# A change to a kernel

A Trainium2 kernel in raw Bass. Each change is traced through the code before it is run; then its result is given, and at the end why.

## The inputs

The reference program's inputs, by name, type and shape:

~~~text
L0_attn_hidden_states: float32 [2, 512, 512]
L0_attn_in_proj_w: float32 [18560, 512]
L0_attn_conv_w: float32 [10240, 1, 4]
L0_attn_conv_b: float32 [10240]
L0_attn_dt_bias: float32 [128]
L0_attn_A_log: float32 [128]
L0_attn_D: float32 [128]
L0_attn_norm_weight: float32 [8192]
L0_attn_out_proj_w: float32 [512, 8192]
L0_ffn_W: float32 [512, 512]
L0_ffn_b: float32 [512]
L0_ffn_A: float32 [64, 512]
L0_ffn_B: float32 [512, 64]
L0_ffn_gate_w: float32 [4, 512]
L0_ffn_gate_b: float32 [4]
~~~

## The kernel

This version passes the check below. Parts that the changes do not touch are left out, as marked.

~~~python
from contextlib import ExitStack
import numpy as np
import concourse.bass as bass
from concourse import mybir
F32 = mybir.dt.float32
F32R = mybir.dt.float32r
U16 = mybir.dt.uint16
ALU = mybir.AluOpType
ACT = mybir.ActivationFunctionType
AXX = mybir.AxisListType.X
P = 128
NB, L, HID = 2, 512, 512
HEADS, HD, STATE, GROUPS, TAPS = 128, 64, 128, 8, 4
# ... lines 14 to 16 left out
NJ = L // P
NS = NJ - 1
STEPS = INTER // P
PER_GROUP = STEPS // GROUPS
# ... lines 21 to 25 left out
UNITS = 2 * GROUPS + STEPS
# ... lines 27 to 53 left out
def mixer_kernel(nc, x, w_step, w_bc, w_dtag, w_out, par, headpar, w_ffn, w_b, b_ffn, b_gate, out):
    with ExitStack() as ctx:
# ... lines 56 to 59 left out
        cs_dram = nc.dram_tensor("cs_rows", [NB, HEADS, L], F32, kind="Internal").ap()
        ec_dram = nc.dram_tensor("ec_rows", [NB, HEADS, L], F32, kind="Internal").ap()
        low_parts = nc.dram_tensor("low_parts", [STEPS, P, 2 * KT * P], F32, kind="Internal").ap()
# ... lines 63 to 77 left out
        btok = sb("btok", [P, GROUPS, NS, P])
        cs_tok = sb("cs_tok", [P, NJ, HEADS])
        dt_tok = sb("dt_tok", [P, NJ, HEADS])
        dd_tok = sb("dd_tok", [P, NS, HEADS])
        cd_bc = sb("cd_bc", [P, NS - 1, HEADS])
        acc = sb("acc", [P, NB, NJ, HID])
# ... lines 84 to 90 left out
        ec_row = sb("ec_row", [P, 2, NS * P])
# ... lines 92 to 95 left out
        xd = sb("xd", [P, NS, P])
        S = sb("S", [P, NS, P])
        yo = sb("yo", [P, NS * P])
# ... lines 99 to 136 left out
        bh, bg, bt, by = bank("bh"), bank("bg"), bank("bt"), bank("by")
        bank_b, bank_c, bank_t, bank_s = (bh, bt), (bg, by), (bh, bg), (bh, bt)
        v_bc, p_m, a_lo, p_lo, p_um = (sem(n) for n in ("v_bc", "p_m", "a_lo", "p_lo", "p_um"))
# ... lines 140 to 152 left out
        a_tap, a_th, a_tg, a_rl, a_ex, a_s1, a_xh, a_sq, a_wh, a_wn, a_woh, a_bt = (sem(n) for n in (
            "a_tap", "a_th", "a_tg", "a_rl", "a_ex", "a_s1", "a_xh", "a_sq", "a_wh", "a_wn", "a_woh", "a_bt"))
        p_wl, p_wol, p_xl, p_sqa, p_rr = (sem(n) for n in ("p_wl", "p_wol", "p_xl", "p_sqa", "p_rr"))
        v_tap, v_h2, v_x, v_xd, v_m, v_s, v_y1, v_off, v_add, v_xg, v_sg, v_g, v_ms, v_acc = (sem(n) for n in (
            "v_tap", "v_h2", "v_x", "v_xd", "v_m", "v_s", "v_y1", "v_off", "v_add", "v_xg", "v_sg", "v_g", "v_ms",
            "v_acc"))
        t_b, t_c, t_gm, t_bt, t_hs, t_g, t_t, t_st, t_d, t_off, t_out, t_ss = (sem(n) for n in (
            "t_b", "t_c", "t_gm", "t_bt", "t_hs", "t_g", "t_t", "t_st", "t_d", "t_off", "t_out", "t_ss"))
        def did(n, per=1, k=None):
            return n * per + (CR + (per if k is None else k))
        def landed(n):
            return 16 * (n // 2 + 1)
        def squares(b, m):
            return CR + (b * STEPS + m + 1) - (b * STEPS + m) // PER_GROUP - 1
# ... lines 167 to 169 left out
        def has(m):
            return 0 <= m < STEPS
        def by_dma(b, m):
            return 1 <= m < STEPS - 1
# ... lines 174 to 177 left out
        def wait_turned(eng, b, m):
            if m < 0:
                b, m = b - 1, m + STEPS
            if b >= 0:
                if by_dma(b, m):
# ... lines 183 to 185 left out
        def bank_y(b, m):
            return bh if b + 1 == NB and m == STEPS - 1 else by
# ... lines 188 to 195 left out
        def step(b, m):
            return b * LOADS + 1 + GROUPS + m
# ... lines 198 to 207 left out
        def _(sp):
# ... lines 209 to 227 left out
            def keep_low(m):
                sp.wait_ge(p_wl, did(step(0, m)))
                sp.dma_start(low_parts[m], wl[:, step(0, m) % 2, :].bitcast(F32)).then_inc(st_low[m % 2], 16)
            def load_low(m):
# ... lines 232 to 236 left out
                sp.dma_start(wl[:, step(1, m) % 2, :].bitcast(F32), low_parts[m]).then_inc(ld_low[m % 2], 16)
# ... lines 238 to 255 left out
            for b in range(NB):
# ... lines 257 to 274 left out
                for m in range(-2, STEPS):
                    n = b * STEPS + m
                    if by_dma(b, m - 1):
# ... lines 278 to 281 left out
                    if m + 2 < STEPS or b + 1 < NB:
                        load(step(b, m + 2))
                    if b == 0 and has(m):
                        keep_low(m)
                    if b == 1 and has(m + 1):
                        load_low(m + 1)
                    if has(m):
                        sp.wait_ge(p_wol, did(n - 2))
                        sp.dma_start(raw_o[:, m % 2, :], w_out[m]).then_inc(ld_rawo[m % 2], 16)
                    if has(m + 1):
# ... lines 292 to 295 left out
                    if has(m):
                        sp.wait_ge(v_off, did(n - 2))
                        for h in range(2):
                            sp.dma_start(ec_row[HD * h:HD * (h + 1), m % 2, :],
                                         ec_dram[b, 2 * m + h:2 * m + h + 1, P:L].broadcast_to([HD, NS * P])) \
# ... lines 301 to 304 left out
        def _(act):
            start(act, (a_half, a_dr, a_tap, a_th, a_tg, a_rl, a_ex, a_s1, a_xh, a_sq, a_wh, a_wn, a_woh, a_bt))
# ... lines 307 to 311 left out
            def last_tap(un, u, src):
                act.wait_ge(v_h2, did(un - 2))
                act.activation(cv[:, u, :], src[:, :], ACT.Identity, bias=par_sb[:, un % UNITS, TAPS:TAPS + 1],
                               scale=par_sb[:, un % UNITS, TAPS - 1:TAPS]).then_inc(a_tap, 1)
            def tanh_conv(n, u, dst):
                act.wait_ge(v_tap, did(n, 3))
                act.activation(dst[:, :], cv[:, u, :], ACT.Tanh, scale=0.5).then_inc(a_th, 1)
            def first_tap(b, g, u, src):
                un = b * UNITS + 2 * g + u
                if g != 1:
                    act.wait_ge(v_h2, did(un - 2 if g == 0 else un - 4))
                elif u == 0:
                    act.wait_ge(p_sqa, squares(b - 1, STEPS - 1))
                else:
                    act.wait_ge(t_ss, did(b * GROUPS - 1))
                act.activation(conv_bc(g, u)[:, :], src[:, :], ACT.Identity, bias=par_sb[:, un % UNITS, TAPS:TAPS + 1],
                               scale=par_sb[:, un % UNITS, TAPS - 1:TAPS]).then_inc(a_tap, 1)
            def tanh_bc(b, g, u, dst):
                act.wait_ge(v_bc, did(bc_unit(b, g, u), 3))
                act.activation(dst[:, :], conv_bc(g, u)[:, :], ACT.Tanh, scale=0.5).then_inc(a_th, 1)
# ... lines 332 to 350 left out
            def drain(g):
                act.wait_ge(p_rr, did(g))
                act.wait_ge(t_out, did(g * PER_GROUP + (PER_GROUP - 1)))
                act.wait_ge(p_acc, did(g - 1, ACT_BLOCKS))
                act.wait_ge(p_lo, g // GROUPS + 1)
# ... lines 356 to 363 left out
            def take_b(b, g):
                act.wait_ge(t_bt, did(b * GROUPS + g))
                act.activation(btok[:, g], bo[3][:, 0:NS * P].rearrange("p (c k) -> p c k", c=NS),
                               ACT.Copy).then_inc(a_bt, 1)
            for b in range(NB):
# ... lines 369 to 378 left out
                act.activation(ag[:, :, :].rearrange("p j c -> p (j c)"), by[:, 0:NJ * AG], ACT.Copy).then_inc(pa, 1)
# ... lines 380 to 384 left out
                for g in range(GROUPS):
# ... lines 386 to 394 left out
                    if g == 0:
                        act.wait_ge(pe_, b * PRO_PE + PE_UT)
                        act.activation(uT, by[:, :], ACT.Copy).then_inc(pa, 1)
# ... lines 398 to 400 left out
                    if g == 2:
                        act.wait_ge(pv, b * PRO_DVE + PRO_DVE_CS)
                        act.activation(ecT, csT, ACT.Exp).then_inc(pa, 1)
                        for c in range(NS):
# ... lines 405 to 412 left out
                    if g == 5:
                        act.wait_ge(pe_, b * PRO_PE + PE_TABD)
                        act.activation(dd_tok[:, :, :], bo[0][:, 0:NS * P].rearrange("p (j h) -> p j h", j=NS), ACT.Copy)
                        act.activation(cd_bc[:, :, :], bo[1][:, 0:(NS - 1) * P].rearrange("p (j h) -> p j h", j=NS - 1),
# ... lines 417 to 419 left out
                for m in range(-2, STEPS + 2):
                    n, un, u = b * STEPS + m, b * UNITS + 2 * GROUPS + m, m % 2
                    mine, other = bank_s[u], bank_s[1 - u]
# ... lines 423 to 427 left out
                    def first_state():
                        act.wait_ge(t_st, did(n - 1))
                        act.wait_ge(t_off, did(n - 2))
                        act.activation(S[:, 0, :], other[:, 0:P], ACT.Copy).then_inc(a_s1, 1)
                    early_split = m > 1 and by_dma(b, m) and (m - 2) % PER_GROUP and (has(m + 2) or b + 1 < NB)
                    def weights_and_state():
# ... lines 434 to 441 left out
                        if early_split:
                            act.wait_ge(t_g, did(n))
                            split_hi(step(b, m + 2))
# ... lines 445 to 449 left out
                    if has(m - 2):
                        act.wait_ge(v_xg, did(n - 2))
                        act.wait_ge(t_out, did(n - 4))
                        act.activation(xh[:, u, :], xg[:, u, :], ACT.Copy).then_inc(a_xh, 1)
                    ended = has(m - 2) and m > 2 and (m - 2) % PER_GROUP == 0
                    if ended and not by_dma(b, m):
                        drain((n - 2) // PER_GROUP - 1)
# ... lines 457 to 459 left out
                    if has(m):
                        act.wait_ge(t_hs, did(n))
                        last_tap(un, u, mine)
                        if ended and by_dma(b, m):
                            drain((n - 2) // PER_GROUP - 1)
                        if m == 0:
                            take_b(b, GROUPS - 2)
                    if has(m - 2):
                        if (m - 2) % PER_GROUP == 0:
                            act.wait_ge(t_ss, did((n - 2) // PER_GROUP - 1))
                            act.activation(sqa[:, :], xg[:, u, :], ACT.Square).then_inc(a_sq, 1)
                        else:
                            act.wait_ge(p_sqa, squares(b, m - 3))
                            act.activation(sq[:, :], xg[:, u, :], ACT.Square).then_inc(a_sq, 1)
                    if has(m):
# ... lines 475 to 477 left out
                        if m < 2:
                            tanh_conv(n, u, mine)
                        act.wait_ge(t_g, did(n))
                        act.wait_ge(v_sg, did(n - 1))
                        if by_dma(b, m - 1):
                            act.wait_ge(ld_turn[turn(b, m - 1) % 2], landed(turn(b, m - 1)))
                        act.activation(tg[:, :], bg[:, :], ACT.Tanh, scale=0.5).then_inc(a_tg, 1)
                        if m >= 2:
                            tanh_conv(n, u, mine)
                    if has(m - 1) and not ahead:
# ... lines 488 to 490 left out
                    if by_dma(b, m):
                        act.wait_ge(v_h2, did(un))
                        act.wait_ge(v_sg, did(n))
# ... lines 494 to 496 left out
                    if has(m):
# ... lines 498 to 502 left out
                    if has(m) and not early_split and (has(m + 2) or b + 1 < NB):
                        act.wait_ge(t_g, did(n))
                        split_hi(step(b, m + 2))
# ... lines 506 to 510 left out
        def _(pool):
            start(pool, (p_tok, p_acc, p_wl, p_wol, p_xl, p_sqa, p_rr))
# ... lines 513 to 540 left out
            def rms(g):
                pool.wait_ge(v_ms, did(g))
# ... lines 543 to 553 left out
                    j = DVE_BLOCKS + i
                    pool.wait_ge(a_dr, did(g, ACT_BLOCKS, i + 1))
                    for cols in pieces(HID):
                        e = pool.tensor_tensor(acc[:, b, j, cols], acc[:, b, j, cols], part[:, i, cols], ALU.add)
                    e.then_inc(p_acc, 1)
            def masked_inputs(b):
                pool.wait_ge(pv, b * PRO_DVE + PRO_DVE_MSK)
                for n, (lo, hi) in enumerate(zip((0, *RANKS), RANKS)):
                    e = pool.tensor_tensor(um.rearrange("p j (r c) -> p j r c", r=2)[:, :, :, lo:hi],
                                           ag[:, :, lo:hi].unsqueeze(2).broadcast_to([P, NJ, 2, hi - lo]),
                                           msk[:, n, :].unsqueeze(2).unsqueeze(3).broadcast_to([P, NJ, 2, hi - lo]),
                                           ALU.mult)
                e.then_inc(p_um, 1)
            def add_ffn(b):
                for i in range(ACT_BLOCKS):
                    pool.wait_ge(a_lo, b * ACT_BLOCKS + i + 1)
                    for cols in pieces(HID):
                        e = pool.tensor_tensor(acc[:, b, DVE_BLOCKS + i, cols], acc[:, b, DVE_BLOCKS + i, cols],
                                               part[:, i, cols], ALU.add)
                e.then_inc(p_lo, 1)
            def add_bias(b, j):
                if j == 0:
                    pool.wait_ge(ld_wb, 48)
                    pool.wait_ge(pv, b * PRO_DVE + PRO_DVE_LORA)
                for cols in pieces(HID):
                    e = pool.tensor_tensor(acc[:, b, j, cols], acc[:, b, j, cols], b_row[:, cols], ALU.add)
                if j == NJ - 1:
                    e.then_inc(pp, 1)
            def inverse_dev(b):
                for h in range(2):
                    pool.wait_ge(pv, b * PRO_DVE + PRO_DVE_VAR1 * (h + 1))
                    pool.tensor_tensor(rstd[:, 2 * h:2 * h + 2], ve[:, 2 * h:2 * h + 2], minus_half[:, 0:2], ALU.pow) \
                        .then_inc(pp, 1)
            for b in range(NB):
                if b == 0:
                    inverse_dev(0)
                    split_lo(dtag(0))
                    split_lo(bc(0, 0))
                    split_ffn_lo(0, 0)
                split_ffn_lo(b, 1)
                if b == 0:
                    scale_consts()
                if b > 0:
                    rms(b * GROUPS - 1)
                split_lo(bc(b, 1))
                if b > 0:
                    add_drained(b - 1, b * GROUPS - 1, range(ACT_BLOCKS))
                masked_inputs(b)
                for g in range(2, GROUPS):
# ... lines 603 to 608 stand in the diff
                        pool.wait_ge(a_ex, did(n - 1))
                        pool.wait_ge(v_g, did(b * GROUPS + min(m - 1, GROUPS - 1)))
                        for cols in pieces(L):
                            e = pool.tensor_tensor(mt[:, 1 - u, 1, cols], mt[:, 1 - u, 1, cols],
                                                   gt[:, (m - 1) % GROUPS, cols], ALU.mult)
                        e.then_inc(p_m, 1)
                    if by_dma(b, m - 1):
                        q = turn(b, m - 1)
                        pool.wait_ge(ld_turn[q % 2], landed(q))
                        pool.wait_ge(t_d, did(n - 2))
                        to = xt[:, :, :].bitcast(U16).rearrange("p j (c two) -> p two j c", two=2)
                        for half in range(2):
                            e = pool.tensor_copy(to[:, half], turned[:, NJ * half:NJ * (half + 1), :])
                        e.then_inc(p_tok, 1)
                    if m == STEPS - 4 and b + 1 < NB:
                        inverse_dev(b + 1)
                    if m == STEPS + 1 and b + 1 < NB:
                        split_ffn_lo(b + 1, 0)
                    if has(m - 2) and (b + 1 < NB or has(m - 1)):
                        pool.wait_ge(a_xh, did(n - 2))
# ... lines 629 to 631 left out
                        e.then_inc(p_xl, 1)
                        if (m - 2) % PER_GROUP:
                            pool.wait_ge(a_sq, did(n - 2))
                            pool.wait_ge(p_sqa, squares(b, m - 3))
                            for cols in pieces(L):
                                e = pool.tensor_tensor(sqa[:, cols], sqa[:, cols], sq[:, cols], ALU.add)
                            e.then_inc(p_sqa, 1)
                    if m >= -1 and b == 0 and (has(m + 1) or (m < STEPS + 1 and b + 1 < NB)):
                        split_lo(step(b, m + 1))
                    if b + 1 == NB and has(m - 2) and m > 2 and (m - 2) % PER_GROUP == 0:
                        add_drained(b, (n - 2) // PER_GROUP - 1, range(ACT_BLOCKS))
                    if has(m - 1):
                        pool.wait_ge(a_woh, did(n - 1))
                        for cols in pieces(HID):
                            e = pool.tensor_tensor(wol[:, 1 - u, cols], raw_o[:, 1 - u, cols],
                                                   woh[:, 1 - u, cols].bitcast(F32), ALU.subtract)
                        e.then_inc(p_wol, 1)
                    if has(m) and has(m - 2) and (m - 2) % PER_GROUP == PER_GROUP - 1:
                        rms((n - 2) // PER_GROUP)
                    if b + 1 < NB and has(m - 2) and m > 2 and (m - 2) % PER_GROUP == 0:
# ... lines 652 to 659 stand in the diff
                e = pool.tensor_tensor(acc[:, NB - 1, 0, cols], acc[:, NB - 1, 0, cols], part[:, 0, cols], ALU.add)
            e.then_inc(p_acc, 1)
        @block.tensor
        def _(pe):
            start(pe, (t_b, t_c, t_gm, t_bt, t_hs, t_g, t_t, t_st, t_d, t_off, t_out, t_ss))
            pe.wait_ge(const_ok, CONST)
            def warm(count):
                for i in range(count):
                    pe.matmul(by[:, chunk(i % NJ)], ident[:, :], ident[:, :], start=True, stop=True)
            warm(12)
            def three(dst, lhs, rhs, stop=True):
                pairs = [(lhs[a], rhs[c]) for a, c in ((0, 0), (0, 1), (1, 0))]
                for n, (a, c) in enumerate(pairs):
                    for k in range(KT):
                        mm = pe.matmul(dst, a(k), c(k), start=(n == 0 and k == 0),
                                       stop=(stop and n == 2 and k == KT - 1))
                return mm
            def weights(w, u, kind):
# ... lines 678 to 685 stand in the diff
                        if b == 1 and m >= 0:
                            pe.wait_ge(ld_low[m % 2], landed(m))
                        else:
                            pe.wait_ge(p_wl, did(n))
                    for k in range(KT):
                        mm = pe.matmul(dst[:, :], weights(w, n % 2, kind)(k), t[:, b, k, :], start=(i == 0 and k == 0),
                                       stop=(i == 2 and k == KT - 1))
                return mm
            def turn_tokens(b, j):
                pe.wait_ge(pv, b * PRO_DVE + (PRO_DVE_VAR + j + 1 if b == 0 or j < 2 else PRO_DVE_XN + j - 1))
                for k in range(KT):
                    mm = pe.transpose(bank_x(b, j)[:, chunk(k)], xn[:, j, chunk(k)], ident[:, :])
                mm.then_inc(pe_, 1)
            def project_dt(b):
                pe.wait_ge(pa, b * PRO_ACT + ACT_XT)
                if b > 0:
                    pe.wait_ge(pv, b * PRO_DVE + PRO_DVE_XN + NJ - 1)
                pe.wait_ge(a_wh, did(dtag(b)))
                for n, (w, t) in enumerate(((wh, xTh), (wl, xTh), (wh, xTl))):
                    if n == 1:
# ... lines 706 to 716 left out
            def turn_ag(b):
                pe.wait_ge(pa, b * PRO_ACT + ACT_AGT)
                pe.wait_ge(v_xg, did(b * STEPS - 1))
                for j in range(NJ):
                    mm = pe.transpose(by[:, AG * j:AG * (j + 1)], agT[:, chunk(j)], ident[0:AG, 0:AG])
# ... lines 722 to 732 left out
            def scores(b, g):
# ... lines 734 to 737 left out
                pe.wait_ge(v_h2, did(b * UNITS + 2 * g + 1))
# ... lines 739 to 742 left out
                pe.wait_ge(a_bt, did(n - 1))
                for c in range(NS):
                    mm = pe.transpose(bo[3][:, chunk(c)], h2[:, u, chunk(c)], ident[:, :])
                mm.then_inc(t_bt, 1)
            for b in range(NB):
# ... lines 748 to 753 left out
                for g in range(GROUPS):
# ... lines 755 to 758 left out
                    else:
                        pe.wait_ge(v_h2, did(b * UNITS + 2 * g - 4))
                    project(bank_b[g % 2], b, bc(b, g), 0).then_inc(t_b, 1)
# ... lines 762 to 765 left out
                    elif g >= 2:
                        pe.wait_ge(v_h2, did(b * UNITS + 2 * g - 3))
                    project(bank_c[g % 2], b, bc(b, g), 1).then_inc(t_c, 1)
                    if g == 0:
                        project_ffn(b)
                        pe.wait_ge(p_um, b + 1)
                        for j in range(NJ):
                            mm = pe.transpose(by[:, chunk(j)], um[:, j, :], ident[:, :])
# ... lines 774 to 780 left out
                    if g == 4:
                        pe.wait_ge(pv, b * PRO_DVE + PRO_DVE_DTT)
                        for dst, src in ((bo[0], csT), (bo[1], dtT)):
                            for j in range(NJ):
                                mm = pe.transpose(dst[:, chunk(j)], src[:, chunk(j)], ident[:, :])
                        mm.then_inc(pe_, 1)
                    if g == 5:
                        pe.wait_ge(pa, b * PRO_ACT + ACT_TAB)
                        pe.wait_ge(pv, b * PRO_DVE + PRO_DVE)
                        for c in range(NS):
                            pe.transpose(bo[0][:, chunk(c)], dtd[:, chunk(c)], ident[:, :])
                        for c in range(1, NS):
                            mm = pe.matmul(bo[1][:, chunk(c - 1)],
                                           ecT[:, P * c + P - 1:P * c + P].broadcast_to([P, P]),
                                           ident[:, :], start=True, stop=True)
                        mm.then_inc(pe_, 1)
                    if g >= 2:
                        scores(b, g - 2)
                for m in range(STEPS + 2):
                    n, un, u = b * STEPS + m, b * UNITS + 2 * GROUPS + m, m % 2
                    mine, other = bank_s[u], bank_s[1 - u]
                    ends = has(m - 2) and (m - 2) % PER_GROUP == PER_GROUP - 1
                    early_state = has(m) and has(m - 2) and by_dma(b, m - 1)
                    def sum_squares(dst, src, start=True, stop=True):
                        of = src[:, :].rearrange("p (j a c) -> p a j c", j=NJ, c=SQ)
                        for a in range(P // SQ):
# ... lines 807 to 813 stand in the diff
                                pe.wait_ge(a_xh, did(n - 2))
                                pe.wait_ge(a_woh, did(n - 2))
                            elif k == 1:
                                pe.wait_ge(p_wol, did(n - 2))
                            elif very_last:
                                pe.wait_ge(v_xl, 1)
                            else:
                                pe.wait_ge(p_xl, did(n - 2))
                        if m == 2:
                            pe.wait_ge(a_bt, did(b * GROUPS + (GROUPS - 1)))
                            pe.wait_ge(v_g, did(b * GROUPS + (GROUPS - 1)))
                        def wait_bank(j):
                            if first and m > 2:
                                if j < DVE_BLOCKS:
                                    pe.wait_ge(v_acc, did((n - 2) // PER_GROUP - 1, DVE_BLOCKS, j + 1))
                                else:
                                    pe.wait_ge(a_dr, did((n - 2) // PER_GROUP - 1, ACT_BLOCKS, j - DVE_BLOCKS + 1))
                        parts = ((xh, woh), (xh, wol), (xl, woh))
                        if very_last:
                            for k in range(3):
                                wait_low(k)
                            for j in range(NJ):
                                for a, c in parts:
                                    mm = pe.matmul(bo[j][:, :], a[:, u, chunk(j)], c[:, u, :], start=False, stop=False,
                                                   skip_group_check=True)
                                mm.then_inc(t_fin, 1)
# ... lines 840 to 847 stand in the diff
                                                   stop=False, skip_group_check=True)
                        if not very_last and 2 in ks:
                            mm.then_inc(t_out, 1)
# ... lines 851 to 857 stand in the diff
                        else:
                            pe.wait_ge(v_sg, did(n - 1))
                        if has(m - 2):
                            pe.wait_ge(v_off, did(n - 2))
                        project(bg, b, step(b, m), 1).then_inc(t_g, 1)
                        if m == 0:
                            scores(b, GROUPS - 1)
                    elif b + 1 < NB and m == STEPS:
                        turn_tokens(b + 1, 0)
                        pe.wait_ge(v_off, did(n - 2))
                        for j in range(1, NJ):
                            turn_tokens(b + 1, j)
                    elif b + 1 < NB:
                        pe.wait_ge(v_off, did(n - 2))
# ... lines 872 to 910 stand in the diff
                    if has(m) and not by_dma(b, m):
                        pe.wait_ge(v_h2, did(un))
                        for j in range(NJ):
# ... lines 914 to 926 stand in the diff
                        output()
                    if b + 1 == NB and m > STEPS:
                        pe.wait_ge(p_sqa, squares(b, m - 3))
                        pe.wait_ge(a_sq, did(n - 2))
                        sum_squares(bt, sqa, stop=False)
                        sum_squares(bt, sq, start=False).then_inc(t_ss, 1)
                        output()
        @block.vector
        def _(dve):
            start(dve, (v_some, v_bc, v_tap, v_h2, v_x, v_xd, v_m, v_s, v_y1, v_off, v_add, v_xg, v_sg, v_g, v_ms, v_acc))
            def taps_bc(b, g, u, src):
                q, un = bc_unit(b, g, u), b * UNITS + 2 * g + u
                for k in range(1, TAPS):
                    if k == 1:
                        dve.wait_ge(a_tap, did(un))
                    else:
                        dve.wait_ge(v_bc, did(q, 3, k - 1))
                    dve.scalar_tensor_tensor(out=conv_bc(g, u)[:, k:], in0=src[:, 0:L - k],
                                             scalar=par_sb[:, un % UNITS, TAPS - 1 - k:TAPS - k],
                                             in1=conv_bc(g, u)[:, k:], op0=ALU.mult, op1=ALU.add).then_inc(v_bc, 1)
            def tap(n, un, u, src, k):
                if k == 1:
                    dve.wait_ge(a_tap, did(un))
                else:
                    dve.wait_ge(v_tap, did(n, 3, k - 1))
                dve.scalar_tensor_tensor(out=cv[:, u, k:], in0=src[:, 0:L - k],
                                         scalar=par_sb[:, un % UNITS, TAPS - 1 - k:TAPS - k], in1=cv[:, u, k:],
                                         op0=ALU.mult, op1=ALU.add).then_inc(v_tap, 1)
            def silu_conv(un, conv, src, dst):
                dve.wait_ge(a_th, did(un))
                dve.scalar_tensor_tensor(out=dst, in0=src[:, :], scalar=1.0, in1=conv[:, :],
                                         op0=ALU.add, op1=ALU.mult).then_inc(v_h2, 1)
            def mean_square(g, src):
                dve.wait_ge(t_ss, did(g))
                dve.wait_ge(p_acc, did(g - 1, ACT_BLOCKS))
                dve.wait_ge(p_lo, g // GROUPS + 1)
                dve.tensor_scalar(ms_rows, src[:, 0:P], 1.0 / (INTER // GROUPS), 4 * EPS, ALU.mult, ALU.add).then_inc(v_some, 1)
                dve.wait_ge(v_some, did(g))
                dve.transpose(ms_cols, ms_rows).then_inc(v_ms, 1)
            def add_group(b, g):
# ... lines 967 to 970 left out
                if not very_last:
                    dve.wait_ge(t_out, did(g * PER_GROUP + (PER_GROUP - 1)))
# ... lines 973 to 979 left out
            def next_state(b, i, c, src):
                for h in range(2):
                    cols = slice(HD * h, HD * (h + 1))
                    dve.scalar_tensor_tensor(out=S[:, c, cols], in0=S[:, c - 1, cols],
                                             scalar=cd_bc[:, c - 1, 2 * i + h:2 * i + h + 1],
                                             in1=src[:, P * c + HD * h:P * c + HD * (h + 1)],
                                             op0=ALU.mult, op1=ALU.add).then_inc(v_s, 1)
# ... lines 987 to 993 left out
            def stats_of(b, j):
                dve.wait_ge(ld_x[b][j], 16)
                tick(b, dve.bn_stats(stats[:, j, :], acc[:, b, j, :]))
            def variance(b, h):
                dve.wait_ge(pv, b * PRO_DVE + done[b])
                for j in (2 * h, 2 * h + 1):
                    tick(b, dve.bn_aggr(mv[:, j, :], stats[:, j, :]))
                dve.wait_ge(pv, b * PRO_DVE + done[b])
                tick(b, dve.tensor_scalar(ve[:, 2 * h:2 * h + 2], mv[:, 2 * h:2 * h + 2, 1], EPS, None, ALU.add))
                assert done[b] == PRO_DVE_VAR1 * (h + 1)
            def norm(b, j):
                dve.wait_ge(pp, b * PRO_POOL + POOL_RSTD + j // 2)
                tick(b, dve.tensor_scalar(xn[:, j, :], acc[:, b, j, :], mv[:, j, 0:1], rstd[:, j:j + 1],
                                          ALU.subtract, ALU.mult))
# ... lines 1008 to 1012 left out
            def soft_log(b):
# ... lines 1014 to 1019 left out
                if b > 0:
                    mean_square(b * GROUPS - 1, bt)
                    dve.wait_ge(v_ms, did(b * GROUPS - 1))
# ... lines 1023 to 1068 left out
            def decays_to_end(b):
                dve.wait_ge(pa, b * PRO_ACT + ACT_DEC)
                dve.wait_ge(t_off, did(b * STEPS - 1))
                link(b, dve.scalar_tensor_tensor(out=dtd, in0=dec, scalar=0.25, in1=dtT[:, 0:NS * P], op0=ALU.mult,
# ... lines 1073 to 1079 left out
            for b in range(NB):
                if b == 0:
                    for h in range(2):
                        stats_of(0, 2 * h)
                        stats_of(0, 2 * h + 1)
                        variance(0, h)
                    for j in range(NJ):
                        norm(0, j)
# ... lines 1088 to 1093 left out
                for g in range(GROUPS):
                    un = b * UNITS + 2 * g
# ... lines 1096 to 1098 left out
                    if g >= 1:
                        silu_conv(un - 1, conv_bc(g - 1, 1), bank_c[(g - 1) % 2], ct[:, g - 1, :])
# ... lines 1101 to 1103 left out
                    silu_conv(un, conv_bc(g, 0), bank_b[g % 2], h2[:, g % 2, :])
# ... lines 1105 to 1111 left out
                for m in range(STEPS + 2):
                    n, un, u = b * STEPS + m, b * UNITS + 2 * GROUPS + m, m % 2
                    mine, other = bank_s[u], bank_s[1 - u]
                    ended = (n - 2) // PER_GROUP - 1 if m - 2 >= PER_GROUP and (m - 2) % PER_GROUP == 0 else None
                    heads = slice(2 * m - 2, 2 * m)
                    ends = has(m) and m >= 2 and (m - 2) % PER_GROUP == PER_GROUP - 1
                    def y_chain():
                        dve.wait_ge(t_off, did(n - 2))
                        dve.wait_ge(ld_ec[u], 2 * landed(n - 2))
                        dve.tensor_tensor(yo[:, :], bg[:, 0:NS * P], ec_row[:, u, :], ALU.mult).then_inc(v_off, 1)
                        dve.wait_ge(v_off, did(n - 2))
                        dve.wait_ge(v_y1, did(n - 2))
                        yb = bank_y(b, m - 2)
                        dve.tensor_tensor(yb[:, P:], yb[:, P:], yo[:, :], ALU.add).then_inc(v_add, 1)
# ... lines 1126 to 1128 left out
                        dve.tensor_tensor(xg[:, u, :], yb[:, :], sg[:, u, :], ALU.mult).then_inc(v_xg, 1)
                    def take_tokens():
                        if by_dma(b, m - 1):
                            dve.wait_ge(p_tok, did(turn(b, m - 1)))
                            x_d, x_t = xt[:, 0:NS, :], xt[:, :, :]
                        else:
                            dve.wait_ge(t_t, did(turned_by_pe(b, m - 1)))
                            x_d = other[:, 0:NS * P].rearrange("p (j c) -> p j c", j=NS)
# ... lines 1137 to 1140 left out
                        dve.tensor_tensor(xd[:, :, :].rearrange("p j (h c) -> p j h c", h=2),
                                          x_d.rearrange("p j (h c) -> p j h c", h=2),
                                          dd_tok[:, :, heads].unsqueeze(3).broadcast_to([P, NS, 2, HD]),
                                          ALU.mult).then_inc(v_xd, 1)
                        dve.wait_ge(t_d, did(n - 2))
                        dve.wait_ge(v_xd, did(n - 1))
                        dve.tensor_tensor(xt[:, :, :].rearrange("p j (h c) -> p j h c", h=2),
                                          x_t.rearrange("p j (h c) -> p j h c", h=2),
                                          dt_tok[:, :, heads].unsqueeze(3).broadcast_to([P, NJ, 2, HD]),
                                          ALU.mult).then_inc(v_x, 1)
                    def mask_decays(heads=2):
                        dve.wait_ge(a_ex, did(n - 1))
                        dve.wait_ge(v_g, did(b * GROUPS + min(m - 1, GROUPS - 1)))
                        dve.tensor_tensor(mt[:, 1 - u, 0:heads], mt[:, 1 - u, 0:heads],
                                          gt[:, (m - 1) % GROUPS, :].unsqueeze(1).broadcast_to([P, heads, L]),
                                          ALU.mult).then_inc(v_m, 1)
                    ahead = m == STEPS and b + 1 == NB
                    if ahead:
                        take_tokens()
                        mask_decays(1)
                    if has(m - 2):
                        y_chain()
                    if m == STEPS and b + 1 < NB:
                        token_lo(b + 1, 0)
                        token_lo(b + 1, 1)
                    if has(m - 1) and not ahead and not by_dma(b, m - 1):
                        take_tokens()
                    if ended is not None:
                        add_group(b, ended)
                    if has(m - 1) and not ahead:
                        mask_decays(2 if b + 1 < NB else 1)
# ... lines 1172 to 1177 stand in the diff
                        if by_dma(b, m - 1):
                            take_tokens()
                        if m == 0:
                            dve.wait_ge(t_bt, did(b * GROUPS + GROUPS - 2))
                            mask_scores(b, GROUPS - 2)
                        def gate_product():
                            dve.wait_ge(a_tg, did(n))
                            dve.scalar_tensor_tensor(out=sg[:, u, :], in0=tg[:, :], scalar=1.0, in1=bg[:, :],
                                                     op0=ALU.add, op1=ALU.mult).then_inc(v_sg, 1)
                        def conv_product():
                            wait_turned(dve, b, m - 2)
                            if m == 1:
                                dve.wait_ge(t_bt, did(b * GROUPS + GROUPS - 1))
                            silu_conv(un, cv[:, u, :], mine, h2[:, u, :])
                        if m < 2:
                            conv_product()
                            gate_product()
                        else:
                            gate_product()
# ... lines 1197 to 1210 stand in the diff
                        dve.wait_ge(v_s, did(n - 1, 4, 2))
                        next_state(b, m - 1, 2, other)
                        dve.wait_ge(t_d, did(n - 1))
                        yb = bank_y(b, m - 1)
                        dve.scalar_tensor_tensor(out=yb[:, :], in0=h2[:, 1 - u, :],
                                                 scalar=par_sb[:, 2 * GROUPS + m - 1, 5:6], in1=yb[:, :],
                                                 op0=ALU.mult, op1=ALU.add).then_inc(v_y1, 1)
                        if ends:
                            mean_square((n - 2) // PER_GROUP, mine)
            dve.wait_ge(a_xh, did(NB * STEPS - 1))
            dve.tensor_tensor(xl[:, 1, :], xg[:, 1, :], xh[:, 1, :].bitcast(F32), ALU.subtract).then_inc(v_xl, 1)
            mean_square(NB * GROUPS - 1, bt)
            add_group(NB - 1, NB * GROUPS - 1)
_HEADS = [h for i in range(STEPS) for h in (16 * (i // 8) + i % 8, 16 * (i // 8) + i % 8 + 8)]
_INS = ["x", "w_step", "w_bc", "w_dtag", "w_out", "par", "headpar", "w_ffn", "w_b", "b_ffn", "b_gate"]
def kernel(**inputs):
    import concourse.bacc as bacc
    from concourse.bass_utils import run_bass_kernel_spmd as run
    np_ = {k.split("_", 1)[1]: np.asarray(v) for k, v in inputs.items()}
    at = {k: np_[k] for k in np_}
# ... lines 1231 to 1257 left out
    for name in _INS:
        a = np.ascontiguousarray(given[name])
        arrays[f"in_{name}"] = a
        args.append(nc.dram_tensor(f"in_{name}", a.shape, F32, kind="ExternalInput").ap())
    out = nc.dram_tensor("out_dram", (NB, L, HID), F32, kind="ExternalOutput").ap()
# ... lines 1263 to 1265 left out
~~~

## The check

Each version is built for the chip and then run in the instruction-level simulator with its race detector on. The run must end, and the outputs must be finite and agree with the reference within bounds. A version can fail by a data race, a semaphore race, a deadlock, NaN or inf, wrong values, a read of memory that it has not written, or a refusal by the build. The simulator fills memory that was never written with NaN and refuses most reads of bytes that still belong to an earlier tile.

## Change 1, to the kernel above

~~~diff
--- before.py
+++ after.py
@@ -603,6 +603,8 @@
                     split_lo(bc(b, g))
                     if g == 3:
                         add_ffn(b)
+                    if g >= GROUPS - NJ:
+                        add_bias(b, g - (GROUPS - NJ))
                 for m in range(-2, STEPS + 2):
                     n, u = b * STEPS + m, m % 2
                     if has(m - 1) and b + 1 == NB:
@@ -652,8 +654,6 @@
                         add_drained(b, (n - 2) // PER_GROUP - 1, range(ACT_BLOCKS - 1))
                     if b + 1 < NB and has(m - 2) and m > 3 and (m - 3) % PER_GROUP == 0:
                         add_drained(b, (n - 3) // PER_GROUP - 1, (ACT_BLOCKS - 1,))
-                    if 2 <= m < 2 + NJ:
-                        add_bias(b, m - 2)
             rms(NB * GROUPS - 1)
             pool.wait_ge(a_dr, did(NB * GROUPS - 1, ACT_BLOCKS, 1))
             for cols in pieces(HID):
@@ -678,8 +678,11 @@
                 return lambda k: w[:, u, (kind * KT + k) * P:(kind * KT + k + 1) * P]
             def tokens(t, b, j=None):
                 return lambda k: t[:, b, k, :] if j is None else t[:, b, k, chunk(j)]
-            def project(dst, b, n, kind):
+            def await_weights(b, n):
                 pe.wait_ge(a_wh, did(n))
+            def project(dst, b, n, kind, awaited=False):
+                if not awaited:
+                    await_weights(b, n)
                 for i, (w, t) in enumerate(((wh, xTh), (wh, xTl), (wl, xTh))):
                     if i == 2:
                         _, m = step_of(n)
@@ -807,7 +810,30 @@
                             mm = pe.matmul(dst[SQ * a:SQ * (a + 1), 0:P].rearrange("p (j c) -> p j c", j=NJ), ones[:, :],
                                            of[:, a], start=start, stop=stop)
                         return mm
-                    def output(ks=range(3)):
+                    def await_states():
+                        pe.wait_ge(v_xd, did(n - 1))
+                        if not by_dma(b, m - 1):
+                            pe.wait_ge(v_x, did(n - 1))
+                        if m > 2 and (m - 2) % PER_GROUP == 0:
+                            pe.wait_ge(v_ms, did((n - 2) // PER_GROUP - 1))
+                        if m == 1:
+                            pe.wait_ge(a_bt, did(b * GROUPS + (GROUPS - 1)))
+                    def await_chunks():
+                        pe.wait_ge(v_x, did(n - 1))
+                        pe.wait_ge(v_m, did(n - 1))
+                        if b + 1 == NB:
+                            pe.wait_ge(p_m, m)
+                        if bank_y(b, m - 1) is by:
+                            pe.wait_ge(v_xg, did(n - 2))
+                    def await_squares():
+                        pe.wait_ge(v_h2, did(un))
+                        pe.wait_ge(p_sqa, squares(b, m - 2))
+                    def await_off():
+                        pe.wait_ge(v_sg, did(min(n, b * STEPS + STEPS - 1)))
+                        pe.wait_ge(v_off, did(n - 2))
+                        pe.wait_ge(a_s1, did(n - 1))
+                        pe.wait_ge(v_s, did(n - 1, 4, 2))
+                    def output(ks=range(3), then=None, awaited=False):
                         first, very_last = (m - 2) % PER_GROUP == 0, n - 2 == NB * STEPS - 1
                         def wait_low(k):
                             if k == 0:
@@ -840,8 +866,11 @@
                         else:
                             for k in ks:
                                 a, c = parts[k]
-                                wait_low(k)
+                                if not awaited:
+                                    wait_low(k)
                                 for j in range(NJ):
+                                    if then and k == ks[-1] and j == NJ - 1:
+                                        then()
                                     if k == 0:
                                         wait_bank(j)
                                     mm = pe.matmul(bo[j][:, :], a[:, u, chunk(j)], c[:, u, :], start=(first and k == 0),
@@ -851,7 +880,7 @@
                     if has(m):
                         if m < 2:
                             pe.wait_ge(v_h2, did(un - 4 + m))
-                        project(mine, b, step(b, m), 0).then_inc(t_hs, 1)
+                        project(mine, b, step(b, m), 0, awaited=m > 2).then_inc(t_hs, 1)
                         if m == 0:
                             scores(b, GROUPS - 2)
                             pe.wait_ge(v_h2, did(un - 3))
@@ -872,39 +901,32 @@
                         project_ag(b + 1)
                     if b + 1 < NB or m < STEPS:
                         if has(m - 2):
-                            output(range(2) if early_state else range(3))
+                            output(range(3), await_states if early_state else None)
                         if m > STEPS:
                             pe.wait_ge(p_sqa, squares(b, m - 2))
                             sum_squares(bt, sqa).then_inc(t_ss, 1)
                     if has(m - 1):
                         g = (m - 1) % GROUPS
-                        pe.wait_ge(v_xd, did(n - 1))
-                        if not by_dma(b, m - 1):
-                            pe.wait_ge(v_x, did(n - 1))
-                        if m > 2 and (m - 2) % PER_GROUP == 0:
-                            pe.wait_ge(v_ms, did((n - 2) // PER_GROUP - 1))
-                        if m == 1:
-                            pe.wait_ge(a_bt, did(b * GROUPS + (GROUPS - 1)))
+                        if not early_state:
+                            await_states()
                         for c in range(NS):
+                            if early_state and c == NS - 1:
+                                await_chunks()
                             mm = pe.matmul(other[:, chunk(c)], btok[:, g, c, :], xd[:, c, :], start=True, stop=True)
                         mm.then_inc(t_st, 1)
-                        if early_state:
-                            output((2,))
                         yb = bank_y(b, m - 1)
-                        pe.wait_ge(v_x, did(n - 1))
-                        pe.wait_ge(v_m, did(n - 1))
-                        if b + 1 == NB:
-                            pe.wait_ge(p_m, m)
-                        if yb is by:
-                            pe.wait_ge(v_xg, did(n - 2))
+                        if not early_state:
+                            await_chunks()
                         for j in range(NJ):
                             for h in range(2):
+                                if early_state and j == NJ - 1 and h == 1:
+                                    if ends:
+                                        await_squares()
+                                    await_off()
                                 mm = pe.matmul(yb[HD * h:HD * (h + 1), chunk(j)], xt[:, j, HD * h:HD * (h + 1)],
                                                mt[:, 1 - u, h, chunk(j)], start=True, stop=True)
                         mm.then_inc(t_d, 1)
                     if ends and m < STEPS:
-                        pe.wait_ge(v_h2, did(un))
-                        pe.wait_ge(p_sqa, squares(b, m - 2))
                         sum_squares(mine, sqa).then_inc(t_ss, 1)
                     if m == STEPS and b + 1 < NB:
                         project_dt(b + 1)
@@ -914,13 +936,13 @@
                             mm = pe.transpose(mine[:, chunk(j)], h2[:, u, chunk(j)], ident[:, :])
                         mm.then_inc(t_t, 1)
                     if has(m - 1):
-                        pe.wait_ge(v_sg, did(min(n, b * STEPS + STEPS - 1)))
-                        pe.wait_ge(v_off, did(n - 2))
+                        if not early_state:
+                            await_off()
                         for c in range(NS):
-                            if c == 0:
-                                pe.wait_ge(a_s1, did(n - 1))
-                            else:
-                                pe.wait_ge(v_s, did(n - 1, 4, 2 * c))
+                            if c == 1:
+                                pe.wait_ge(v_s, did(n - 1, 4, 4))
+                            if c == NS - 1 and early_state and has(m + 1):
+                                await_weights(b, step(b, m + 1))
                             mm = pe.matmul(bg[:, chunk(c)], S[:, c, :], ct[:, g, chunk(c + 1)], start=True, stop=True)
                         mm.then_inc(t_off, 1)
                     if b + 1 == NB and m == STEPS:
@@ -1172,6 +1194,14 @@
                     if m == STEPS and b + 1 < NB:
                         token_lo(b + 1, 2)
                         token_lo(b + 1, 3)
+                    if b + 1 < NB and STEPS - 12 <= m < STEPS - 6:
+                        h, part_of = divmod(m - (STEPS - 12), 3)
+                        if part_of < 2:
+                            stats_of(b + 1, 2 * h + part_of)
+                        else:
+                            variance(b + 1, h)
+                    if b + 1 < NB and STEPS - NJ <= m < STEPS:
+                        norm(b + 1, m - (STEPS - NJ))
                     if has(m):
                         for k in range(1, TAPS):
                             tap(n, un, u, mine, k)
@@ -1197,14 +1227,6 @@
                             conv_product()
                         if m == 0:
                             mask_scores(b, GROUPS - 1)
-                    if b + 1 < NB and STEPS - 12 <= m < STEPS - 6:
-                        h, part_of = divmod(m - (STEPS - 12), 3)
-                        if part_of < 2:
-                            stats_of(b + 1, 2 * h + part_of)
-                        else:
-                            variance(b + 1, h)
-                    if b + 1 < NB and STEPS - NJ <= m < STEPS:
-                        norm(b + 1, m - (STEPS - NJ))
                     if has(m - 1):
                         dve.wait_ge(a_s1, did(n - 1))
                         next_state(b, m - 1, 1, other)
~~~

### Trace

**Step 1, inventory.**
- Pool prologue: `add_bias(b, g - (GROUPS - NJ))` for g = 4..7 replaces the calls at m = 2..5. Touches `acc[:, b, j]`, `b_row`, `pp`.
- PE `project`: the `a_wh` wait becomes `await_weights`, skipped when `awaited`.
- PE helpers: `await_states`, `await_chunks`, `await_squares`, `await_off`.
- PE `output`: `then` fires before its last matmul; k = 2 no longer follows the state matmuls.
- PE: step projection takes `awaited=m > 2`.
- PE state, chunk, squares and off blocks: waits move ahead of the preceding block's last matmul. Touches `other`, `by`, `bg`, `mine`, `bo`, `t_st`, `t_d`, `t_off`, `t_ss`.
- Vector: `stats_of`, `variance`, `norm` for b+1 move ahead of the taps.

**Step 2, range of `early_state`.** NJ = 4, NS = 3, PER_GROUP = 8 and STEPS = 64 (128 heads of 64, over 128). `has(m) and has(m - 2) and by_dma(b, m - 1)` holds for m = 2..63.

**Step 3, is a weight wait lost?** `project(mine, ..., awaited=m > 2)` skips at m = 3..63. At iterations 2..62, `if c == NS - 1 and early_state and has(m + 1): await_weights(b, step(b, m + 1))` covers steps 3..63. m = 0, 1, 2 still wait themselves, and the kind-1 projection always waits. Every read of `wh` stays behind its `a_wh` value on the PE queue.

**Step 4, can that wait hang before `t_off`?** At PE m it needs `split_hi(step(b, m + 1))`, which ACT issues in iteration m-1 after `t_g` of m-1. ACT m-1 visibly waits for t_g(m-1), v_h2(m-1), v_sg(m-1) and t_st(m-2). A drain there, at m-1 = 10, waits for `t_out` of step 7, signalled at PE 9. None needs t_off(m-1). Lines 498 to 502 are hidden.

**Step 5, does `output` with `then` hang?** Before its last matmul the PE waits for v_xd(m-1). On Vector iteration m the order is y_chain, mask_decays, taps, take_tokens. y_chain needs t_off(m-2), from PE m-1; the taps need t_hs(m), issued earlier in PE m; take_tokens needs p_tok, for which Pool waits on t_d(m-2), from PE m-1. `add_group` at m = 10 needs t_out of step 7, from PE 9. Nothing needs t_out(m-2).

The k = 2 part now waits for p_xl(m-2) before the state. Pool gives that after `p_m` (b = 1), which waits for a_ex(m-1). Could a_ex depend on t_st(m-1)? mask_decays waits for a_ex(m-1) before take_tokens produces the v_xd that the state already required, so a_ex must precede t_st in the old order too. That cycle is absent.

**Step 6, `await_chunks` before the last state matmul.** v_x(m-1) is the next Vector instruction after v_xd and waits for t_d(m-2); v_m is earlier; p_m reaches m at Pool iteration m; v_xg(m-2) ends y_chain. None needs t_st(m-1). The bank test is true for every early m, since m-1 ≤ 62 gives `by`.

**Step 7, `await_off` before the last chunk matmul.** This holds back t_d(m-1).
- v_sg(m): gate_product follows a_tg, from t_g(m).
- a_s1(m-1): `first_state` needs t_st(m-1), now signalled, and t_off(m-2).
- v_s(…, 2): Vector runs `next_state(b, m - 1, 1, other)` after a_s1.

The Vector wait `t_d, did(n - 1)` stands after both next_state calls, so v_s precedes it. y1 then follows t_d. There is no loop here.

Counts: two increments per chunk, c = 1 and c = 2. Old values were 2 at c = 1 and 4 at c = 2. Now 2 is in `await_off` and `if c == 1: ... did(n - 1, 4, 4)` covers c = 2. S[:, 0], S[:, 1] and S[:, 2] are each waited for before being read. At m = 1, 64 and 65 `await_off` is called before the off loop; asking for v_s 2 before c = 0 depends on no t_off of that step.

**Step 8, the squares block.** v_h2 and p_sqa left `if ends and m < STEPS`. That block runs at m = 9, 17, .., 57, all early, so `await_squares` runs before its last chunk matmul. v_h2(m) comes from conv_product, ahead of Vector's t_d(m-1) wait; p_sqa comes from Pool m after p_xl. m = 65 keeps its own p_sqa wait. The last write to `mine` stays behind Vector's reading of it.

**Step 9, m = 63.** The transposes into `mine` keep their v_h2 wait and sit between chunks and off. `await_off` needs no t_t, because take_tokens for step 63 runs at Vector 64.

**Step 10, Vector `norm` earlier.** At m = 60, j = 0 waits for `pp` from `inverse_dev(1)`, in Pool 60 after p_tok. Pool gets there with t_d(58), from PE 59, and the turned tiles of step 59; `pv` for the variances comes from Vector 53..58. Pool 59's `add_drained` needs ACT's drain at 58. None needs Vector 60's taps. `tick` order on `pv` is unchanged, with variance at 55 and 58, and token_lo at 64 after norm at 63.

**Step 11, `add_bias` in the prologue.** `pp` order stays inverse_dev(0), add_bias(0), inverse_dev(1), add_bias(1), so its values keep their meaning. The waits `ld_wb, 48` and `PRO_DVE_LORA` travel with j = 0. Could Pool hang at g = 4, withholding `split_lo` for groups 5..7? `split_lo(bc(b, 4))` precedes the call, and `add_ffn` at g = 3 already waited for ACT's share. Vector's share is on hidden lines; PE overwrites bo[0] and bo[1] at g = 4, which suggests it is drained by then.

Does Pool's add_ffn order with add_bias on the same rows? Both work element by element on the same partitions. The Trainium skill's GPSIMD reference says each Q7 core takes its own 16 partitions and starts the next instruction when its share of the last is finished, with stale reads arising across cores. The new pair stays within a core. add_group for group 0 comes at m = 10, and the bias is now earlier still. How split_lo waits on PE is hidden.

**Step 12, weighing.** No hoisted wait visibly closes a cycle, and every removed wait reappears earlier on the same queue. The riskiest new dependence is `await_off` ahead of t_d, closed by next_state preceding Vector's `t_d, did(n - 1)`. The remaining risk is the early `PRO_DVE_LORA` wait, or a hidden ACT wait. The forecast is a pass.

Verdict before the run: it passes the check (chance of passing: 82 in 100).

### Result

The version failed with a data race.

~~~text
RaceCondition: Single-core race (core 0)
READ(acc) without proper synchronization with prior op WRITE(acc) which is Pool instruction #50, but this READ is only synchronized with Pool instructions through #49.
Prior Instruction I-7580 :  PL TensorTensor wait:S[a_lo]>=1 out=[dt.float32@acc_set+512:[[4096, 128], [1, 256]]] in=[dt.float32@acc_set+512:[[4096, 128], [1, 256]], dt.float32@part_set:[[1536, 128], [1, 256]]] op=AluOpType.add 
Current Instruction I-7602 :  PL TensorTensor out=[dt.float32@acc_set+512:[[4096, 128], [1, 256]]] in=[dt.float32@acc_set+512:[[4096, 128], [1, 256]], dt.float32@b_row_set:[[512, 128], [1, 256]]] op=AluOpType.add 
~~~

## Trying a fix

The message pairs two Pool instructions. Prior I-7580, Pool #50, waits for `a_lo` at 1 and adds `part` into `acc` at offset 512: batch 0, block 1, first 256 columns, in `add_ffn(0)` at g = 3. Current I-7602 reads those elements to add `b_row`: `add_bias(0, 1)` at g = 5. It is synchronized only through #49. The call `add_bias(b, g - (GROUPS - NJ))` set this off: from m = 2, later handshakes likely carried the ordering. Step 11 took equal partitions and queue order for enough; the check wants a completion. `add_ffn` posts `p_lo` on its last addition, yet Pool never visibly waits for it. A repair can supply that wait, `b + 1`, before block 1. At j = 0 one wait covers all three blocks, both batches, and the move stays.

~~~diff
--- before.py
+++ after.py
@@ -575,4 +575,5 @@
                 if j == 0:
                     pool.wait_ge(ld_wb, 48)
+                    pool.wait_ge(p_lo, b + 1)
                     pool.wait_ge(pv, b * PRO_DVE + PRO_DVE_LORA)
                 for cols in pieces(HID):
~~~

`add_ffn(b)` raises `p_lo` once per batch, so `b + 1` is reached by Pool work already issued at g = 3, and the wait cannot deadlock. It covers every block `add_bias` reads after `add_ffn`; block 0 keeps its `pv` wait. The `p_lo` waits elsewhere use the same uncorrected count. What could remain is a race between `add_bias` and `add_drained`, though `p_xl`, `t_out` and `a_dr` connect them, or a fault in the PE moves that this one hid. Chance of passing: 83 in 100.

The patched version passed the check.

The run confirms that awaiting `p_lo` closes the race, and no second fault shows; the patched version was not run on a chip. It cures the fault by awaiting a real completion, and the whole change stays. Block 0, which `add_ffn` does not write, waits too. What ordered the pair from m = 2 remains a guess at left-out lines. No other printed place needs mending.

## Why change 1 failed

Under this check, an earlier place on the Pool queue does not order two read-modify-writes of the same bytes; a wait that brings back the first one's completion does. The rule comes from the message. Before the change, Pool's `a_xh` wait likely covered the pair, through PE work gated by later Pool increments. Harm on a chip is unclear: both operands start at partition 0, so each Q7 core rereads its own partitions.

The trace in hindsight. Step 11 asked exactly the right question, "Does Pool's add_ffn order with add_bias on the same rows?", and closed it because "The new pair stays within a core". The Trainium skill's warning about different cores was turned into a guarantee for one core, and the check's race detector was assumed to share it. Step 12 then named only the early `PRO_DVE_LORA` wait or a hidden ACT wait as the remaining risk, which left this pair out.

The printed code gave a sign. Pool waits on its own semaphore before updating `sqa` again: `pool.wait_ge(p_sqa, squares(b, m - 3))`. Listing what the old place at m = 2 had behind it, such as `pool.wait_ge(a_xh, did(n - 2))`, would have raised the question of what the new place loses.

Step 7 also has a small slip: at m = 65 `has(m - 1)` is false, so `await_off` is not called there; outside the early case m = 1 and 64 call it. Step 10 misdates the statistics: `STEPS - 12 <= m < STEPS - 6` is m = 52 to 57, with the variances at 54 and 57, not 53 to 58 with 55 and 58; its argument about order does not depend on this.

To carry over. When a Pool instruction is moved closer to an earlier Pool write of SBUF bytes that it reads, find the wait that brings back that write's completion; queue order, or staying within one Q7 core, does not satisfy this race check.
